# A change to a kernel

A Trainium2 kernel in Tile for eight cores. Each change is traced through the code before it is run; then its result is given, and at the end why.

## The inputs

From the reference program:

~~~python
kernel_name = 'mk_flamingo_gated_d1_seqx_r2_88a314'
~~~

The reference program's inputs, by name, type and shape, before any split over the cores:

~~~text
x: bfloat16 [4, 2048, 512]
ctx_1024: bfloat16 [4, 128, 512]
g_xattn: bfloat16 [1]
g_ffn: bfloat16 [1]
L0_xattn_Wq: bfloat16 [512, 512]
L0_xattn_bq: bfloat16 [512]
L0_xattn_Wk: bfloat16 [512, 512]
L0_xattn_bk: bfloat16 [512]
L0_xattn_Wv: bfloat16 [512, 512]
L0_xattn_bv: bfloat16 [512]
L0_ffn_Wr: bfloat16 [512, 8]
L0_ffn_br: bfloat16 [8]
L0_ffn_W1: bfloat16 [8, 512, 2048]
L0_ffn_b1: bfloat16 [8, 2048]
L0_ffn_W2: bfloat16 [8, 2048, 512]
L0_ffn_b2: bfloat16 [8, 512]
~~~

## The kernel

This version passes the check below.

~~~python
import contextlib
import itertools
import concourse.bass as bass
from concourse import mybir
from concourse.libnrt import (
    PhysicalAddress,
    get_dma_mask_from_physical,
    logical_to_physical_core_id,
)
BF = mybir.dt.bfloat16
F32 = mybir.dt.float32
U32 = mybir.dt.uint32
AF = mybir.ActivationFunctionType
ALU = mybir.AluOpType
AX = mybir.AxisListType
ET = mybir.EngineType
P = 128
D = 512
KT = D // P
F = 2048
FT = F // P
T = 8
CTX = 128
E = 8
EPS = 1e-5
PRE = 256
def input_shard_spec():
    return {
        "x": (("core_a", "core_b"), "hbm", None),
        "ctx_1024": (("core_a", "core_b"), None, None),
    }
def rank0_of(arm):
    rank = arm.logical % 8
    dst = logical_to_physical_core_id(arm.logical - rank, arm.node_id_4 & 1, trn_type="TRN2")
    pa = PhysicalAddress.from_phys(dst, node_id=arm.node_id_4)
    mask = get_dma_mask_from_physical(arm.pa.phys, dst)
    return rank, pa, mask
def kernel(tc, ins, outs):
    nc = tc.nc
    x_in = ins["x"][0, :, :].rearrange("(t p) d -> t p d", p=P)
    out_v = outs[0][:, :, :].rearrange("b (h t p) d -> t p (b h) d", h=2, p=P)
    W1 = ins["L0_ffn_W1"]
    W2 = ins["L0_ffn_W2"]
    groups = [list(range(8))]
    with (
        tc.sbuf_pool(name="w", bufs=1) as wp,
        tc.sbuf_pool(name="st", bufs=4) as sp,
        tc.psum_pool(name="ps", bufs=1) as pp,
        contextlib.ExitStack() as es,
    ):
        att = contextlib.ExitStack()
        ap = att.enter_context(tc.sbuf_pool(name="att", bufs=1))
        ctx_sb = ap.tile([P, D], BF, name="ctx_sb")
        wk = ap.tile([P, KT, D], BF, name="wk")
        wq = ap.tile([P, KT, D], BF, name="wq")
        wv = ap.tile([P, KT, D], BF, name="wv")
        xs = [ap.tile([P, 2, D], BF, name=f"x{t}") for t in range(4)]
        w1 = [wp.tile([P, KT, 512], BF, name=f"w1_{c}") for c in range(4)]
        w2 = [wp.tile([P, 4, D], BF, name=f"w2_{c}") for c in range(4)]
        w1p = wp.tile([P, E, KT, PRE], BF, name="w1p")
        land = [wp.tile([P, 7, D], BF, name=f"land{t}") for t in range(T)]
        peer = wp.tile([1, E], F32, name="peer")
        ident = wp.tile([P, P], BF, name="ident")
        bqe = ap.tile([P, KT, P], BF, name="bqe")
        warm = ap.tile([P, 512], BF, name="warm")
        ones = wp.tile([P, 1], BF, name="ones")
        sel = wp.tile([P, P], BF, name="sel")
        mhalf = wp.tile([P, 2], F32, name="mhalf")
        dummy = wp.tile([P, 1], F32, name="dummy")
        bq_sb = wp.tile([P, KT], BF, name="bq_sb")
        g_bc = wp.tile([P, 2], BF, name="g_bc")
        bv_row = ap.tile([1, D], BF, name="bv_row")
        b1_raw = ap.tile([P, P], BF, name="b1_raw")
        wr_bf = ap.tile([P, KT, E], BF, name="wr_bf")
        br_bf = wp.tile([1, E], BF, name="br_bf")
        tg = wp.tile([P, 2], F32, name="tg")
        tgx = wp.tile([P, 1], F32, name="tgx")
        wr = wp.tile([P, KT, E], F32, name="wr")
        brh = wp.tile([1, E], F32, name="brh")
        ctxT = ap.tile([P, KT, CTX], BF, name="ctxT")
        k0t = ap.tile([P, KT, CTX], BF, name="k0t")
        wqT = [ap.tile([P, KT, P], BF, name=f"wqT{k}") for k in range(KT)]
        a_sb = ap.tile([P, KT, CTX], BF, name="a_sb")
        sb = ap.tile([P, CTX], BF, name="sb")
        v_sb = ap.tile([P, D], BF, name="v_sb")
        b1T = wp.tile([P, E, FT], F32, name="b1T")
        n1T = [ap.tile([P, KT, P], BF, name=f"n1T{t}") for t in range(T)]
        n2T = [wp.tile([P, KT, 512], BF, name=f"n2T{c}") for c in range(2)]
        x1 = [wp.tile([P, D], F32, name=f"x1_{t}") for t in range(T)]
        n2 = [ap.tile([P, D], BF, name=f"n2_{t}") for t in range(T)]
        gsum = wp.tile([P, KT], F32, name="gsum")
        mine = wp.tile([1, E], F32, name="mine")
        man = contextlib.ExitStack()
        man.enter_context(tc.manual_schedule())
        nc.gpsimd.memset(ident[:], 0.0)
        nc.gpsimd.affine_select(
            out=ident[:], in_=ident[:], compare_op=ALU.not_equal, fill=1.0, base=0, pattern=[[-1, P]], channel_multiplier=1
        )
        cc = es.enter_context(
            tc.collective(replica_groups=groups, sems=T + 1, shared_outs=[peer[:]] + [l[:] for l in land])
        )
        nc.gpsimd.memset(bqe[:], 0.0)
        def xsl(t):
            return xs[t // 2][:, t % 2]
        def ld_x(j):
            nc.sync.dma_start(xs[j][:], x_in[2 * j : 2 * j + 2].rearrange("t p d -> p t d"))
        nc.sync.dma_start(ctx_sb[:], ins["ctx_1024"][0])
        ld_x(0)
        ld_x(1)
        nc.sync.dma_start(wk[:], ins["L0_xattn_Wk"].rearrange("(k p) h -> p k h", p=P))
        ld_x(2)
        nc.sync.dma_start(bq_sb[:], ins["L0_xattn_bq"].rearrange("(k p) -> p k", p=P), allow_slow_non_contiguous=True)
        nc.sync.dma_start(wq[:], ins["L0_xattn_Wq"].rearrange("(k p) h -> p k h", p=P))
        ld_x(3)
        nc.sync.dma_start(wv[:], ins["L0_xattn_Wv"].rearrange("(k p) h -> p k h", p=P))
        nc.sync.dma_start(g_bc[:, 0:1], ins["g_xattn"].rearrange("(o d) -> o d", o=1).broadcast_to([P, 1]))
        nc.sync.dma_start(g_bc[:, 1:2], ins["g_ffn"].rearrange("(o d) -> o d", o=1).broadcast_to([P, 1]))
        nc.sync.dma_start(bv_row[:], ins["L0_xattn_bv"].rearrange("(o d) -> o d", o=1))
        nc.sync.dma_start(b1_raw[:], ins["L0_ffn_b1"].rearrange("e (t f) -> (e t) f", f=P))
        nc.sync.dma_start(wr_bf[:], ins["L0_ffn_Wr"].rearrange("(k p) e -> p k e", p=P))
        nc.sync.dma_start(br_bf[:], ins["L0_ffn_br"].rearrange("(o e) -> o e", o=1))
        for e in range(E):
            nc.sync.dma_start(w1p[:, e], W1[e, :, 0:PRE].rearrange("(k p) f -> p k f", p=P))
        nc.vector.memset(warm[:], 0.0)
        nc.vector.memset(ones[:], 1.0)
        nc.vector.memset(sel[:], 0.0)
        nc.vector.memset(sel[0:1, :], 1.0)
        nc.vector.memset(sel[32:33, :], 1.0)
        nc.gpsimd.memset(mhalf[:], -0.5)
        nc.scalar.activation(dummy[:], ones[:], AF.Exp)
        def fill(n):
            wps = pp.tile([P, 512], F32, name="wps", tag="mm", bufs=3)
            for i in range(n):
                nc.tensor.matmul(wps[:], warm[:, 0:P], warm[:], start=True, stop=True)
        def tpose(src):
            tp = pp.tile([P, KT, P], BF, name="tp", tag="tp", bufs=2)
            for k in range(len(src)):
                nc.tensor.transpose(tp[:, k], src[k], ident[:])
            return tp
        def cols(ap_):
            return [ap_[:, k * P : (k + 1) * P] for k in range(KT)]
        def stats(srcs, first=None):
            st = [sp.tile([P, 6], F32, name="st") for _ in range(2)]
            mv = sp.tile([P, 2, 2], F32, name="mv")
            for i in range(2):
                nc.vector.bn_stats(st[i][:], srcs[i])
            for i in range(2):
                nc.vector.bn_aggr(mv[:, i], st[i][:])
            ve = sp.tile([P, 2], F32, name="ve")
            nc.gpsimd.tensor_scalar(ve[:], mv[:, :, 1], EPS, None, ALU.add)
            rs = sp.tile([P, 2], F32, name="rs")
            nc.gpsimd.tensor_tensor(rs[:], ve[:], mhalf[:], ALU.pow)
            return mv, rs
        n1s = {}
        def norm1(g, mv, rs):
            for i in range(2):
                n1 = ap.tile([P, D], BF, name="n1", bufs=4)
                nc.vector.tensor_scalar(
                    n1[:], xsl(2 * g + i), mv[:, i, 0:1], rs[:, i : i + 1], ALU.subtract, ALU.mult
                )
                n1s[2 * g + i] = n1
        def n1_T(t, eng=1):
            tp = tpose(cols(n1s[t]))
            if eng:
                nc.scalar.copy(n1T[t][:], tp[:])
            else:
                nc.vector.tensor_copy(n1T[t][:], tp[:])
        def wq_T(k, eng):
            tp = tpose(cols(wq[:, k]))
            if eng:
                nc.scalar.copy(wqT[k][:], tp[:])
            else:
                nc.vector.tensor_copy(wqT[k][:], tp[:])
        def ln1(g):
            return stats([xsl(2 * g), xsl(2 * g + 1)])
        fill(5)
        tp = tpose(cols(ctx_sb))
        nc.scalar.copy(ctxT[:], tp[:])
        fill(6)
        q0 = ln1(0)
        q1 = ln1(1)
        nc.gpsimd.tensor_copy(bqe[:, :, 0:1], bq_sb[:].unsqueeze(2))
        nc.gpsimd.tensor_copy(bqe[:, :, 32:33], bq_sb[:].unsqueeze(2))
        kps = pp.tile([P, KT, CTX], F32, name="kps", tag="mm", bufs=3)
        for h in range(KT):
            for k in range(KT):
                nc.tensor.matmul(kps[:, h], wk[:, k, h * P : (h + 1) * P], ctxT[:, k], start=(k == 0), stop=(k == KT - 1))
        norm1(0, *q0)
        nc.scalar.copy(k0t[:], kps[:])
        n1_T(0)
        n1_T(1)
        q2 = ln1(2)
        norm1(1, *q1)
        fill(4)
        wq_T(0, 1)
        wq_T(1, 0)
        fill(2)
        wq_T(2, 1)
        wq_T(3, 0)
        sbp = pp.tile([P, CTX], F32, name="sbp", tag="s", bufs=2)
        for h in range(KT):
            nc.tensor.matmul(sbp[:], bqe[:, h], k0t[:, h], start=(h == 0), stop=(h == KT - 1))
        fill(2)
        aps = pp.tile([P, KT, CTX], F32, name="aps", tag="mm", bufs=3)
        for k in range(KT):
            for h in range(KT):
                nc.tensor.matmul(aps[:, k], wqT[k][:, h], k0t[:, h], start=(h == 0), stop=(h == KT - 1))
        norm1(2, *q2)
        q3 = ln1(3)
        nc.vector.tensor_copy(sb[:], sbp[:])
        n1_T(2)
        nc.scalar.copy(a_sb[:], aps[:])
        nc.vector.tensor_tensor(sb[32:64, :], sbp[32:64, :], sb[32:64, :], ALU.subtract)
        n1_T(3)
        vps = pp.tile([P, D], F32, name="vps", tag="mm", bufs=3)
        for k in range(KT):
            nc.tensor.matmul(vps[:], ctxT[:, k], wv[:, k], start=(k == 0), stop=False)
        nc.tensor.matmul(vps[:], sel[0:1, :], bv_row[:], start=False, stop=True)
        nc.scalar.activation(tg[:], g_bc[:], AF.Tanh)
        nc.gpsimd.tensor_scalar(tgx[:], tg[:, 0:1], float(1.0 / D**0.5), None, ALU.mult)
        scr = {}
        def front(g):
            s = pp.tile([P, 2, CTX], F32, name="s", tag="s", bufs=2)
            for i in range(2):
                for k in range(KT):
                    nc.tensor.matmul(s[:, i], n1T[2 * g + i][:, k], a_sb[:, k], start=(k == 0), stop=False)
                nc.tensor.matmul(s[:, i], sel[:], sb[:], start=False, stop=True)
            nm = sp.tile([P, 2], F32, name="nm")
            nc.vector.tensor_reduce(nm[:], s[:], AX.X, ALU.max, negate=True)
            pr = ap.tile([P, 2, CTX], BF, name="pr", bufs=2)
            sm = sp.tile([P, 2], F32, name="sm")
            for i in range(2):
                nc.scalar.activation(pr[:, i], s[:, i], AF.Exp, bias=nm[:, i : i + 1], accum_out=sm[:, i : i + 1])
            scr[g] = (pr, sm)
        def soft(g):
            pr, sm = scr[g]
            rsm = sp.tile([P, 2], F32, name="rsm")
            nc.vector.reciprocal(rsm[:], sm[:])
            pn = ap.tile([P, 2, CTX], BF, name="pn", bufs=2)
            for i in range(2):
                nc.vector.tensor_scalar(pn[:, i], pr[:, i], rsm[:, i : i + 1], None, ALU.mult)
            tp = tpose([pn[:, 0], pn[:, 1]])
            pT = ap.tile([P, 2, P], BF, name="pT", bufs=3)
            nc.scalar.copy(pT[:], tp[:, 0:2])
            return pT
        back = {}
        def attend(g, pT):
            os = []
            for i in range(2):
                t = 2 * g + i
                o = pp.tile([P, D], F32, name="o", tag="mm", bufs=3)
                nc.tensor.matmul(o[:], ident[:], xsl(t), start=True, stop=False)
                nc.tensor.matmul(o[:], pT[:, i], v_sb[:], start=False, stop=True)
                os.append(o)
            if g < 3:
                for i in range(2):
                    nc.scalar.copy(x1[2 * g + i][:], os[i][:])
            return os
        def ln2(g, os):
            if g < 3:
                back[g] = stats([x1[2 * g][:], x1[2 * g + 1][:]])
            else:
                nc.scalar.copy(x1[2 * g + 1][:], os[1][:])
                back[g] = stats([os[0][:], x1[2 * g + 1][:]])
                nc.scalar.copy(x1[2 * g][:], os[0][:])
        gps = pp.tile([P, 16], F32, name="gps", tag="g", bufs=1)
        def norm2(g, act):
            mv, rs = back[g]
            for i in range(2):
                t = 2 * g + i
                if i == 0 and act:
                    nb = sp.tile([P, 1], F32, name="nb")
                    nc.gpsimd.tensor_scalar(nb[:], mv[:, i, 0:1], rs[:, i : i + 1], -1.0, ALU.mult, ALU.mult)
                    nc.scalar.activation(n2[t][:], x1[t][:], AF.Identity, bias=nb[:], scale=rs[:, i : i + 1])
                else:
                    nc.vector.tensor_scalar(
                        n2[t][:], x1[t][:], mv[:, i, 0:1], rs[:, i : i + 1], ALU.subtract, ALU.mult
                    )
        def gaccum(g):
            for t in (2 * g, 2 * g + 1):
                for k in range(KT):
                    nc.tensor.matmul(
                        gps[:, k : k + 1],
                        n2[t][:, k * P : (k + 1) * P],
                        ones[:],
                        start=(t == 0 and k == 0),
                        stop=(t == T - 1 and k == KT - 1),
                        skip_group_check=True,
                    )
        def n2_T(t, eng):
            tp = tpose(cols(n2[t]))
            dst = n2T[t // 4][:, :, (t % 4) * P : (t % 4 + 1) * P]
            if eng:
                nc.scalar.copy(dst, tp[:])
            else:
                nc.vector.tensor_copy(dst, tp[:])
        front(0)
        nc.vector.tensor_scalar(v_sb[:], vps[:], tgx[:], None, ALU.mult)
        n1_T(4)
        norm1(3, *q3)
        pT0 = soft(0)
        n1_T(5)
        front(1)
        n1_T(6, 0)
        o0 = attend(0, pT0)
        n1_T(7)
        front(2)
        pT1 = soft(1)
        ln2(0, o0)
        o1 = attend(1, pT1)
        front(3)
        pT2 = soft(2)
        ln2(1, o1)
        o2 = attend(2, pT2)
        pT3 = soft(3)
        norm2(0, 0)
        n2_T(0, 1)
        ln2(2, o2)
        o3 = attend(3, pT3)
        gaccum(0)
        n2_T(1, 1)
        norm2(1, 0)
        ln2(3, o3)
        n2_T(2, 1)
        gaccum(1)
        n2_T(3, 1)
        norm2(2, 0)
        tp = tpose([b1_raw[:]])
        nc.vector.tensor_copy(b1T[:].rearrange("p e t -> p (e t)"), tp[:, 0])
        nc.vector.tensor_copy(wr[:], wr_bf[:])
        nc.vector.tensor_scalar(brh[:], br_bf[:], 0.5, None, ALU.mult)
        gaccum(2)
        n2_T(4, 1)
        norm2(3, 0)
        n2_T(5, 1)
        gaccum(3)
        nc.vector.tensor_copy(gsum[:], gps[:, 0:KT])
        lps = pp.tile([P, 16], F32, name="lps", tag="g", bufs=1)
        fill(1)
        for k in range(KT):
            nc.tensor.matmul(lps[0:1, 0:E], gsum[:, k : k + 1], wr[:, k], start=(k == 0), stop=(k == KT - 1))
        nc.vector.scalar_tensor_tensor(mine[:], lps[0:1, 0:E], 1.0 / 2048, brh[:], ALU.mult, ALU.add)
        got = cc.sems[T]
        for arm in tc.SwitchCoreId([ET.Pool], n=128):
            to = PhysicalAddress(arm.pa.node_id, arm.pa.rid, arm.pa.pnc ^ 1)
            cc.remote_dma(
                peer[:], mine[:], remote_sem=got, pid=to.pnc, routing_id=to.rid, dma_engine_mask=1
            )
        cc.wait_inc(got, 1, acquire=[peer[:]])
        n2_T(6, 1)
        n2_T(7, 0)
        fill(7)
        lg = wp.tile([1, E], F32, name="lg")
        nc.vector.tensor_tensor(lg[:], mine[:], peer[:], ALU.add)
        mx = wp.tile([1, 8], F32, name="mx")
        ix = wp.tile([1, 8], U32, name="ix")
        nc.vector.max(mx[:], lg[:])
        nc.vector.max_index(ix[:], mx[:], lg[:])
        e_sp = nc.sync.value_load(ix[0:1, 0:1], min_val=0, max_val=E - 1)
        e_pool = nc.gpsimd.value_load(ix[0:1, 0:1], min_val=0, max_val=E - 1)
        e_pe = nc.tensor.value_load(ix[0:1, 0:1], min_val=0, max_val=E - 1)
        b1 = wp.tile([P, FT], F32, name="b1")
        nc.gpsimd.tensor_copy(b1[:], b1T[:, bass.ds(e_pool, 1), :].rearrange("p o t -> p (o t)"))
        man.close()
        att.close()
        fp = es.enter_context(tc.sbuf_pool(name="ffn", bufs=1, reuse_waits="tile"))
        for c in range(4):
            lo = PRE if c == 0 else 0
            nc.sync.dma_start(
                w1[c][:, :, lo:],
                W1[bass.ds(e_sp, 1), :, c * 512 + lo : (c + 1) * 512].rearrange("o (k p) f -> p (o k) f", p=P),
            )
        for c in range(4):
            nc.sync.dma_start(
                w2[c][:],
                W2[bass.ds(e_sp, 1), c * 512 : (c + 1) * 512, :].rearrange("o (k p) f -> p (o k) f", p=P),
            )
        b2_bc = fp.tile([P, D], BF, name="b2_bc")
        nc.sync.dma_start(b2_bc[:], ins["L0_ffn_b2"][bass.ds(e_sp, 1), :].broadcast_to([P, D]))
        tb2 = fp.tile([P, D], F32, name="tb2")
        nc.gpsimd.tensor_scalar(tb2[:], b2_bc[:], tg[:, 1:2], None, ALU.mult)
        for t in range(T):
            nc.gpsimd.tensor_tensor(x1[t][:], x1[t][:], tb2[:], ALU.add)
        hT = {}
        turn = itertools.cycle((("mm", 3), ("s", 2), ("mm", 3), ("s", 2), ("mm", 3)))
        def acc():
            tag, n = next(turn)
            return pp.tile([P, 512], F32, name="ps", tag=tag, bufs=n)
        def mm1(c, f):
            ps = acc()
            for k in range(KT):
                if f * P < PRE:
                    wt = w1p[:, bass.ds(e_pe, 1), k, f * P : (f + 1) * P].rearrange("p o f -> p (o f)")
                else:
                    wt = w1[f // 4][:, k, (f % 4) * P : (f % 4 + 1) * P]
                nc.tensor.matmul(ps[:], wt, n2T[c][:, k], start=(k == 0), stop=(k == KT - 1))
            h = fp.tile([P, 512], BF, name=f"hT{f}", bufs=2 if f * P < PRE else 1)
            hT[c, f] = h
            if f % 2:
                nc.vector.tensor_scalar(h[:], ps[:], b1[:, f : f + 1], 0.0, ALU.add, ALU.max)
            else:
                nc.scalar.activation(h[:], ps[:], AF.Relu, bias=b1[:, f : f + 1])
        npre = PRE // P
        for c in range(2):
            for f in range(npre):
                mm1(c, f)
        if True:
            for c in range(2):
                for f in range(npre, FT):
                    mm1(c, f)
                for tt in range(4):
                    t = c * 4 + tt
                    ps = acc()
                    for f in range(FT):
                        nc.tensor.matmul(
                            ps[:],
                            hT[c, f][:, tt * P : (tt + 1) * P],
                            w2[f // 4][:, f % 4],
                            start=(f == 0),
                            stop=(f == FT - 1),
                        )
                    ot = fp.tile([P, D], BF, name=f"ot{t}")
                    nc.vector.scalar_tensor_tensor(ot[:], ps[:], tg[:, 1:2], x1[t][:], ALU.mult, ALU.add)
                    recv = cc.sems[t]
                    for arm in tc.SwitchCoreId([ET.Pool, ET.SP], n=256):
                        rank, pa, mask = rank0_of(arm)
                        if rank:
                            cc.remote_dma(
                                land[t][:, rank - 1], ot[:], remote_sem=recv, pid=pa.pnc, routing_id=pa.rid, dma_engine_mask=mask
                            )
                        else:
                            nc.sync.dma_start(out_v[t, :, 0], ot[:])
                            cc.wait_inc(recv, 80, acquire=[land[t][:]])
                            nc.sync.dma_start(out_v[t, :, 1:8], land[t][:])
~~~

## The check

Each version is built for the chip and then run in the instruction-level simulator with its race detector on. The run must end, and the outputs must be finite and agree with the reference within bounds. A version can fail by a data race, a semaphore race, a deadlock, NaN or inf, wrong values, a read of memory that it has not written, or a refusal by the build. The simulator fills memory that was never written with NaN and refuses most reads of bytes that still belong to an earlier tile. Tile gives a tile its slot at its first write; tiles of one tag take their slots in the order in which the code first writes them, while other ready work may be reordered; a deadlock over slots is found when the kernel is built.

## Change 1, to the kernel above

~~~diff
--- before.py
+++ after.py
@@ -200,24 +200,24 @@
         sbp = pp.tile([P, CTX], F32, name="sbp", tag="s", bufs=2)
         for h in range(KT):
             nc.tensor.matmul(sbp[:], bqe[:, h], k0t[:, h], start=(h == 0), stop=(h == KT - 1))
-        fill(2)
+        n1_T(2)
+        norm1(2, *q2)
         aps = pp.tile([P, KT, CTX], F32, name="aps", tag="mm", bufs=3)
         for k in range(KT):
             for h in range(KT):
                 nc.tensor.matmul(aps[:, k], wqT[k][:, h], k0t[:, h], start=(h == 0), stop=(h == KT - 1))
-        norm1(2, *q2)
         q3 = ln1(3)
+        nc.scalar.copy(a_sb[:], aps[:])
+        n1_T(3)
         nc.vector.tensor_copy(sb[:], sbp[:])
-        n1_T(2)
-        nc.scalar.copy(a_sb[:], aps[:])
-        nc.vector.tensor_tensor(sb[32:64, :], sbp[32:64, :], sb[32:64, :], ALU.subtract)
-        n1_T(3)
         vps = pp.tile([P, D], F32, name="vps", tag="mm", bufs=3)
         for k in range(KT):
             nc.tensor.matmul(vps[:], ctxT[:, k], wv[:, k], start=(k == 0), stop=False)
         nc.tensor.matmul(vps[:], sel[0:1, :], bv_row[:], start=False, stop=True)
+        nc.vector.tensor_tensor(sb[32:64, :], sbp[32:64, :], sb[32:64, :], ALU.subtract)
         nc.scalar.activation(tg[:], g_bc[:], AF.Tanh)
         nc.gpsimd.tensor_scalar(tgx[:], tg[:, 0:1], float(1.0 / D**0.5), None, ALU.mult)
+        n1_T(4)
         scr = {}
         def front(g):
             s = pp.tile([P, 2, CTX], F32, name="s", tag="s", bufs=2)
@@ -252,17 +252,27 @@
                 nc.tensor.matmul(o[:], ident[:], xsl(t), start=True, stop=False)
                 nc.tensor.matmul(o[:], pT[:, i], v_sb[:], start=False, stop=True)
                 os.append(o)
+            return os
+        def ln2(g, os):
+            st = [sp.tile([P, 6], F32, name="st") for _ in range(2)]
+            mv = sp.tile([P, 2, 2], F32, name="mv")
             if g < 3:
                 for i in range(2):
-                    nc.scalar.copy(x1[2 * g + i][:], os[i][:])
-            return os
-        def ln2(g, os):
-            if g < 3:
-                back[g] = stats([x1[2 * g][:], x1[2 * g + 1][:]])
+                    nc.vector.bn_stats(st[i][:], os[i][:])
+                nc.gpsimd.tensor_copy(x1[2 * g][:], os[0][:])
+                nc.scalar.copy(x1[2 * g + 1][:], os[1][:])
             else:
                 nc.scalar.copy(x1[2 * g + 1][:], os[1][:])
-                back[g] = stats([os[0][:], x1[2 * g + 1][:]])
+                nc.vector.bn_stats(st[0][:], os[0][:])
+                nc.vector.bn_stats(st[1][:], x1[2 * g + 1][:])
                 nc.scalar.copy(x1[2 * g][:], os[0][:])
+            for i in range(2):
+                nc.vector.bn_aggr(mv[:, i], st[i][:])
+            ve = sp.tile([P, 2], F32, name="ve")
+            nc.gpsimd.tensor_scalar(ve[:], mv[:, :, 1], EPS, None, ALU.add)
+            rs = sp.tile([P, 2], F32, name="rs")
+            nc.gpsimd.tensor_tensor(rs[:], ve[:], mhalf[:], ALU.pow)
+            back[g] = mv, rs
         gps = pp.tile([P, 16], F32, name="gps", tag="g", bufs=1)
         def norm2(g, act):
             mv, rs = back[g]
@@ -295,17 +305,16 @@
             else:
                 nc.vector.tensor_copy(dst, tp[:])
         front(0)
+        n1_T(5)
         nc.vector.tensor_scalar(v_sb[:], vps[:], tgx[:], None, ALU.mult)
-        n1_T(4)
         norm1(3, *q3)
+        front(1)
         pT0 = soft(0)
-        n1_T(5)
-        front(1)
         n1_T(6, 0)
         o0 = attend(0, pT0)
         n1_T(7)
+        pT1 = soft(1)
         front(2)
-        pT1 = soft(1)
         ln2(0, o0)
         o1 = attend(1, pT1)
         front(3)
@@ -313,7 +322,7 @@
         ln2(1, o1)
         o2 = attend(2, pT2)
         pT3 = soft(3)
-        norm2(0, 0)
+        norm2(0, 1)
         n2_T(0, 1)
         ln2(2, o2)
         o3 = attend(3, pT3)
~~~

### Trace

**1. The hunks, in order.**
- Hunk 1a: `fill(2)` before `aps` goes (one `mm` tile fewer). `n1_T(2)` and `norm1(2, *q2)` take its place (tag `tp`, tag `n1`).
- Hunk 1b: the `a_sb` copy and `n1_T(3)` move ahead of the `sb` copy. The subtract into `sb[32:64]` moves behind the `vps` matmuls. `n1_T(4)` is brought forward.
- Hunk 2: `attend` no longer copies to `x1`. `ln2` allocates `st`, `mv`, `ve`, `rs` itself. For `g < 3` it runs `bn_stats` on `os[i]`, then `nc.gpsimd.tensor_copy(x1[2 * g][:], os[0][:])` and a ScalarE copy of `os[1]`.
- Hunk 3: `n1_T(5)` precedes the `v_sb` write; `front(1)` precedes `soft(0)`; `soft(1)` precedes `front(2)`.
- Hunk 4: `norm2(0, 0)` becomes `norm2(0, 1)`.

**2. Are the `n1` tiles written before they are transposed?** `n1_T(2)` reads `n1s[2]`, set by `norm1(1, *q1)`, which stands before the `wq_T` calls. `n1_T(3)` reads `n1s[3]` from the same call. `n1_T(4)` reads `n1s[4]` from `norm1(2, *q2)`, now before `aps`, and `n1_T(5)` reads `n1s[5]` from it too. Tag `n1` has 4 slots:
- `norm1(0)` takes slots 0 and 1, and `norm1(1)` takes 2 and 3.
- `norm1(2)` takes 0 and 1 again; their readers `n1_T(0)` and `n1_T(1)` are issued before it.
- `norm1(3)` takes 2 and 3 again, after `n1_T(2)` and `n1_T(3)`.

Every reuse has its readers earlier in the code, so no cycle arises here.

**3. Does tag `tp` with 2 slots hold?** Each `tpose` is followed directly by its evacuating copy in `n1_T`, `wq_T`, `soft` or `n2_T`. For `n1_T(2)`, the tile before it is `wq_T(3, 0)`'s, copied by VectorE ahead of `norm1(2)`. The third tile from any point finds a copy already issued, which frees the slot.

**4. Tag `s`, 2 slots: does the later subtract hold a slot too long?** `sbp` takes slot 0. `front(0)` takes slot 1. `front(1)` takes slot 0 and must wait for both readers of `sbp`: `nc.vector.tensor_copy(sb[:], sbp[:])` and the `sb[32:64, :]` subtract. Both stand before `def front`, and the subtract needs only `sbp` and `sb`. `front(2)` takes slot 1 after the `tensor_reduce` and two `Exp` activations of `front(0)`. `front(3)` takes slot 0 after `front(1)`'s. Closed.

The `sb` rows are complete for the bias matmul: the copy covers all 128 partitions, the subtract corrects 32..63, and `sel` is one at rows 0 and 32. `front(0)` issues `nc.tensor.matmul(s[:, i], sel[:], sb[:], ...)` after both. The subtract reads one PSUM operand and one SBUF operand, which VectorE may do.

**5. `front(1)` before `soft(0)`: tags `pr` and `pn`.** `pr` has 2 slots: `front(0)` takes 0, `front(1)` takes 1, `front(2)` takes 0 again. `soft(0)`, the reader of slot 0, stands before `front(2)`. `front(3)` takes slot 1 again, and `soft(1)` is ahead of it. `scr[1]` exists before `soft(1)`. `sm` and `nm` have 4 slots for four uses each.

**6. Tag `mm`, 3 slots, now that `attend` does not evacuate.** Calling the slot of `vps` V, the two tiles of `attend(0)` take the next two, A and B. Their previous tenants are older and have readers issued earlier: `aps` is read by the `a_sb` copy. `attend(1)` takes V, freed by the `v_sb` write, and A, freed by `ln2(0, o0)`, which stands between `attend(0)` and `attend(1)`. `attend(2)` takes B and V, after `ln2(1, o1)`. `attend(3)` takes A and B after `ln2(2, o2)`. The order of evacuations before reuse is sound, provided that those copies can be issued at all.

The removed `fill(2)` drops one rotation of warm-up products, which no instruction reads.

**7. The operands of the new `ln2`.** `os[0]` is `o = pp.tile([P, D], F32, name="o", tag="mm", bufs=3)`, and `pp` is `tc.psum_pool(name="ps", bufs=1)`. So `os[0]` and `os[1]` lie in PSUM.
- `nc.vector.bn_stats(st[i][:], os[i][:])`: one PSUM input of fp32, 512 elements, one bank. Legal for VectorE; the old `g == 3` branch has a like read of `os[0]`.
- `nc.scalar.copy(x1[2 * g + 1][:], os[1][:])`: ScalarE reads PSUM. Legal.
- `nc.gpsimd.tensor_copy(x1[2 * g][:], os[0][:])`: the input is the PSUM tile and the engine is GpSimd.

Can that last one be legal? The Trainium skill's PSUM page states that GpSimd can neither read nor write PSUM, and that a GpSimd instruction with a PSUM operand fails the back end's verifier. The engine here is named outright as `nc.gpsimd`, not left to a choice of engine, so nothing in the code routes the copy elsewhere.

**8. Is the copy reached, and is it new as a kind?** `ln2(0, o0)` enters `if g < 3` with g = 0, and then 1 and 2. Three such instructions are emitted: `x1[0]`, `x1[2]` and `x1[4]` from the first tile of each pair. The other GpSimd instructions, old and new, take SBUF only: `ve` from `mv`, `rs` from `ve` and `mhalf`, `tgx` from `tg`, `nb` from `mv` and `rs`, `bqe` from `bq_sb`, `b1` from `b1T`, and `x1` plus `tb2`. In the previous text `x1[2 * g + i]` was filled by `nc.scalar.copy`, so this PSUM read is introduced by the change. The finding is an operand that the hardware rules forbid.

**9. The remaining places.** `norm2(0, 1)` takes the branch with `nb = mean * rs * -1`, then Identity with scale `rs` and bias `nb`: `x*rs - mean*rs`, the same value as the VectorE form. `nb` is [P, 1] fp32 from pool `sp`. `back[g] = mv, rs` has the shape that `norm2` unpacks. `bn_aggr` follows both `bn_stats` in either branch, and both `mv[:, i]` are written. For `g == 3`, `x1[7]` is written before its `bn_stats`. No semaphore or collective line changes.

**10. Weighing.** The reorderings in hunks 1 and 3 and the activation form in hunk 4 trace through without a slot cycle, an unwritten read or a changed value. The GpSimd copy out of PSUM in `ln2` is certain on every schedule and is met when the kernel is built, before any simulated instruction could race or hang. The forecast is a refusal by the build at the first such `tensor_copy`, with g = 0.

Verdict before the run: the build refuses it (chance of passing: 2 in 100).

### Result

The version was refused by the build.

~~~text
ValueError: I-523 (InstTensorCopy): ins[0], tensor 'o_479', is in PSUM, which the Pool engine (nc.gpsimd) cannot read or write, and the compiler refuses it. Issue this instruction on nc.vector or nc.scalar, or give it a tensor in SBUF
~~~

## Trying a fix

Steps 7 and 8 of the trace already found this fault: the refused `InstTensorCopy` reads 'o_479', the PSUM tile `os[0]`, on `nc.gpsimd` in `ln2`. A repair has to issue that copy on an engine that reads PSUM; one line serves g = 0, 1 and 2.

~~~diff
--- before.py
+++ after.py
@@ -260,5 +260,5 @@
                 for i in range(2):
                     nc.vector.bn_stats(st[i][:], os[i][:])
-                nc.gpsimd.tensor_copy(x1[2 * g][:], os[0][:])
+                nc.scalar.copy(x1[2 * g][:], os[0][:])
                 nc.scalar.copy(x1[2 * g + 1][:], os[1][:])
             else:
~~~

ScalarE may read PSUM and already made this copy before the change, so no GpSimd instruction keeps a PSUM operand. The statistics still come from `os[i]`, as the change wanted. What remains is the risk of a second fault in the reordering, above all a cycle over the three `mm` slots or the two `tp` slots under the manual schedule; steps 3, 4 and 6 found none, and every copy precedes the reuse of its slot. Chance of passing: 88 in 100.

The patched version passed the check.

The run confirms the patched version on this check as a whole; it was not run on a chip. The patch cures the fault for the check and adds no wait of its own. It gives up one part of the change: both `x1` copies of `ln2` now stand in ScalarE's queue instead of being split between two engines. No run tested the moved `n1_T`, `front` and `soft` calls or `norm2(0, 1)` alone.

## Why change 1 failed

The deciding rule is that Pool cannot read or write PSUM, whatever memory the destination is in. It stands in the message and in the Trainium skill's PSUM page. Before the change, `nc.scalar.copy` in `attend` filled `x1` for `g < 3`, and in `ln2` for `g == 3`, so no GpSimd instruction read an `o` tile. Likely the refused copy is that of `ln2(0, o0)`, as no loop index is printed.

On a chip. The build refuses this version, so no program exists and nothing reaches a chip.

The trace in hindsight. Step 7 decided it: it followed `os[0]` back to the PSUM pool `pp` and set that against the engine named in the copy. Step 8 counted the three such copies correctly, for `x1[0]`, `x1[2]` and `x1[4]`. Its list of the other GpSimd instructions leaves out, among others, the memsets, the `affine_select`, the `value_load` of `ix` and the one that makes `tb2` from `b2_bc`; these too take SBUF only.

One detail of step 6 is wrong by the code: it says that the previous tenants of A and B "have readers issued earlier", but only `aps` has one. Counting the `mm` tiles in order, the tenant of A before `attend(0)` is the tile of the `fill(2)` that remains, which nothing reads, so the conclusion stands.

Step 5 announces "tags `pr` and `pn`" but never counts `pn`. It has 2 slots, and each tile's readers, the transposes, are inside the same `soft` call, so nothing was missed.

The patched version differs in this line alone and passes, which settles for that check the doubts of steps 2 to 6 and 9: the moved transposes, the slots of `n1`, `tp`, `s`, `pr` and `mm`, and `norm2(0, 1)`.

To carry over. When a change puts an instruction of any kind on `nc.gpsimd`, trace each operand, input or output, back to the pool that made it: a tile from a PSUM pool is illegal there, even if the destination is in SBUF.
